# A change to a kernel

A Trainium2 kernel in Tile for eight cores. Each change is traced through the code before it is run; then its result is given, and at the end why.

## The inputs

From the reference program:

~~~python
kernel_name = 'mk_adj_resnorm_d2_adj_r2_9e34f1'
~~~

The reference program's inputs, by name, type and shape, before any split over the cores:

~~~text
x: bfloat16 [4096, 256]
adj: bfloat16 [4096, 4096]
L0_gnn_Wks: bfloat16 [8, 256, 64]
L0_gnn_Wqs: bfloat16 [8, 256, 64]
L0_gnn_Wvs: bfloat16 [8, 256, 64]
L0_gnn_Wo: bfloat16 [8, 64, 256]
L1_gnn_W_neigh: bfloat16 [256, 256]
L1_gnn_b_neigh: bfloat16 [256]
L1_gnn_W_self: bfloat16 [256, 256]
L1_gnn_b_self: bfloat16 [256]
~~~

## The kernel

This version passes the check below.

~~~python
import ml_dtypes
import numpy as np
import concourse.bass as bass
from concourse import mybir
A = mybir.AluOpType
F = mybir.ActivationFunctionType
X = mybir.AxisListType.X
BF = mybir.dt.bfloat16
F32 = mybir.dt.float32
F16 = mybir.dt.float16
U32 = mybir.dt.uint32
TA, TB = 4, 8
P = 128
NI = 4
NH = 8
NT = 32
BIG = 1.0e16
OFF = -1.0e4
CAP = 50.0
LO, HI = 1.0e-25, 1.0e20
def input_shard_spec():
    return {}
def ap_of(t, offset, pattern):
    return bass.AP(t.tensor if hasattr(t, "tensor") else t, offset, pattern)
def kernel(tc, ins, outs):
    nc = tc.nc
    x, adj = ins["x"], ins["adj"]
    Wk, Wq, Wv, Wo = (ins["L0_gnn_" + n] for n in ("Wks", "Wqs", "Wvs", "Wo"))
    Wn, bn = ins["L1_gnn_W_neigh"], ins["L1_gnn_b_neigh"]
    Ws, bs = ins["L1_gnn_W_self"], ins["L1_gnn_b_self"]
    out = outs[0]
    pid = nc.sync.partition_id()
    bfn = ml_dtypes.bfloat16
    cb = np.zeros((P, 5 * P + 2), np.float32)
    cb[:, 0:P] = np.eye(P)
    kk, mm = np.meshgrid(np.arange(P), np.arange(P), indexing="ij")
    cb[:, P:2 * P] = np.where(kk < mm, 0.0, -1.0)
    cb[:, 2 * P:3 * P] = (np.arange(P) - P)[None, :]
    cb[:, 3 * P:4 * P] = np.eye(P)
    cb[:64, 4 * P] = 1.0
    cb[64:, 4 * P + 1] = 1.0
    cb[:, 4 * P + 2:] = 1.0
    cb_d = nc.inline_tensor(cb.astype(bfn), name="cb_c")
    cf = np.zeros((P, 3 * 64), np.float32)
    cf[:, 0:32] = (np.arange(32) % TA != 0)[None, :]
    cf[:, 32:64] = (np.arange(32) % TB != 0)[None, :]
    cf[:, 64:P] = np.concatenate([np.eye(64), np.eye(64)], 0)
    cf[:, P:] = (cf[:, 64:P] - 1) * -OFF
    cf_d = nc.inline_tensor(cf, name="cf_c")
    nid_d = nc.inline_tensor(np.tile(np.arange(8, dtype=np.float32)[:, None, None], (1, P, 1)), name="nid_c")
    xr = x[:, :].rearrange("(p i c) d -> c p i d", i=NI, c=8)
    adr = adj[:, :].rearrange("(p i c) m -> c p i m", i=NI, c=8)
    from contextlib import ExitStack
    with ExitStack() as es:
        cp = es.enter_context(tc.sbuf_pool(name="consts", bufs=1))
        wp = es.enter_context(tc.sbuf_pool(name="work", bufs=2))
        inner = es.enter_context(ExitStack())
        pp = es.enter_context(tc.psum_pool(name="ps", bufs=2))
        adjp = inner.enter_context(tc.sbuf_pool(name="adjp", bufs=1))
        ohp = inner.enter_context(tc.sbuf_pool(name="ohp", bufs=4))
        ep = inner.enter_context(tc.sbuf_pool(name="ep", bufs=4))
        boff = cp.tile([P, 1], F32, name="boff")
        nc.vector.memset(boff[:], OFF)
        b01 = cp.tile([P, 1], F32, name="b01")
        nc.vector.memset(b01[:], 0.01)
        mh5 = cp.tile([P, 1], F32, name="mh5")
        nc.vector.memset(mh5[:], -0.5)
        maskT = cp.tile([P, NI, 12, 64], BF, name="maskT")
        warm = maskT[:, 0].rearrange("p u q -> p (u q)")[:, 0:512]
        nc.vector.memset(warm, 0.0)
        tab = cp.tile([P, 1], F32, name="tab")
        nc.scalar.activation(tab[:], b01[:], F.Exp)
        aT = cp.tile([P, NI, 32, 129], F16, name="aT")
        ids = cp.tile([P, 32], F32, name="ids")
        nc.gpsimd.iota(ids[:], pattern=[[1, 32]], base=-2048, channel_multiplier=32, allow_small_or_imprecise_dtypes=True)
        for i in range(NI):
            nc.gpsimd.tensor_copy(aT[:, i, :, 64], ids[:])
        xg = cp.tile([P, NI, 12, 256], BF, name="xg")
        def heat(n):
            for k in range(n):
                pw = pp.tile([P, 512], F32, name="pw", tag="z%d" % (k % 3), bufs=1)
                nc.tensor.matmul(pw[:], lhsT=warm[:, 0:P], rhs=warm, start=True, stop=True)
        heat(12)
        ao = [adjp.tile([P, 4096], BF, name="ao", bufs=4) for i in range(NI)]
        xo = cp.tile([P, NI, 256], BF, name="xo")
        wq = cp.tile([P, 2, NH, 64], BF, name="wq")
        wk = cp.tile([P, 2, NH, 64], BF, name="wk")
        wv = cp.tile([P, 2, NH, 64], BF, name="wv")
        cbt = cp.tile([P, 5 * P + 2], BF, name="cbt")
        nc.scalar.dma_start(out=cbt[:], in_=cb_d[:, :])
        def load_w(t, w):
            for a in range(2):
                nc.sync.dma_start(out=t[:, a], in_=w[:, a * P:(a + 1) * P, :].rearrange("h p k -> p h k"))
        def load_a(i):
            nc.sync.dma_start(out=ao[i][:], in_=adr[bass.ds(pid, 1), :, i, :].rearrange("c p m -> (c p) m"))
        load_a(0)
        nc.sync.dma_start(out=xo[:], in_=xr[bass.ds(pid, 1)].rearrange("c p i d -> (c p) i d"))
        load_w(wq, Wq)
        load_w(wk, Wk)
        cft = cp.tile([P, 3 * 64], F32, name="cft")
        nc.sync.dma_start(out=cft[:], in_=cf_d[:, :])
        dg16 = cp.tile([P, NI], BF, name="dg16")
        for i in range(NI):
            nc.sync.dma_start(out=dg16[:, i:i + 1], in_=bass.AP(adj, pid * 4097 + i * 8 * 4097, [[32 * 4097, P], [1, 1]]))
        load_a(1)
        load_w(wv, Wv)
        load_a(2)
        wo = cp.tile([P, 4, 256], BF, name="wo")
        nc.sync.dma_start(out=wo[:], in_=Wo[:, :, :].rearrange("(b t) k o -> (t k) b o", t=2))
        wn = cp.tile([P, 2, 256], BF, name="wn")
        ws = cp.tile([P, 2, 256], BF, name="ws")
        nc.sync.dma_start(out=wn[:], in_=Wn[:, :].rearrange("(a p) d -> p a d", p=P))
        nc.sync.dma_start(out=ws[:], in_=Ws[:, :].rearrange("(a p) d -> p a d", p=P))
        brow = cp.tile([P, 2, 256], BF, name="brow")
        nc.sync.dma_start(out=brow[0:1, 0, :], in_=bn[None, :])
        nc.sync.dma_start(out=brow[0:1, 1, :], in_=bs[None, :])
        load_a(3)
        ident, rankm, iom = cbt[:, 0:P], cbt[:, P:2 * P], cbt[:, 2 * P:3 * P]
        idsel, ones = cbt[:, 3 * P:4 * P + 2], cbt[:, 4 * P + 2:]
        def copy(k, dst, src):
            (nc.scalar.copy if k else nc.vector.tensor_copy)(dst, src)
        ring = [0]
        def bank(shape, dt, wide=True):
            tags = ("m", "z0", "sc", "m", "z1", "pk", "m", "z2") if wide else ("m",)
            ring[0] += 1
            tag = tags[ring[0] % len(tags)]
            return pp.tile(shape, dt, name="bk", tag=tag, bufs=3 if tag == "m" else 1)
        def transposes(dst, srcs, k=0, wide=True):
            for j, (d, ss) in enumerate(zip(dst, srcs)):
                pt = bank([P, len(ss), P], BF, wide)
                for e, s1 in enumerate(ss):
                    nc.tensor.transpose(pt[:, e, :], s1, ident)
                copy((j + k) % 2, d, pt[:])
        wkT = cp.tile([P, 4, 256], BF, name="wkT")
        xoT = cp.tile([P, 2, NI, P], BF, name="xoT")
        qT = cp.tile([P, 4, 512], BF, name="qT")
        qps = {}
        def head_blocks(w):
            return [[w[:, a, 2 * b:2 * b + 2, :].rearrange("p h k -> p (h k)") for a in range(2)] for b in range(4)]
        def prep_q():
            transposes([wkT[:, b].rearrange("p (a d) -> p a d", a=2) for b in range(4)], head_blocks(wk))
            transposes([xoT[:, a] for a in range(2)], [[xo[:, i, a * P:(a + 1) * P] for i in range(NI)] for a in range(2)])
            for b in range(4):
                pm = bank([P, 512], F32)
                for a in range(2):
                    nc.tensor.matmul(pm[:], lhsT=wq[:, a, 2 * b:2 * b + 2, :].rearrange("p h k -> p (h k)"),
                                     rhs=xoT[:, a].rearrange("p i q -> p (i q)"), start=(a == 0), stop=(a == 1))
                (nc.scalar.mul if b % 2 else nc.vector.tensor_scalar_mul)(qT[:, b, :], pm[:], 0.125)
        def prep_qp(i, wide=False):
            qps[i] = ep.tile([P, 2, 2, NH, 64], BF, name="qp", bufs=2)
            for a in range(2):
                pm = [bank([P, 4, P], F32, wide) for f in range(2)]
                for b in range(4):
                    for f in range(2):
                        r = slice(64 * f, 64 * f + 64)
                        nc.tensor.matmul(pm[f][:, b, :], lhsT=wkT[r, b, a * P:(a + 1) * P], rhs=qT[r, b, i * P:(i + 1) * P], start=True, stop=True)
                for f in range(2):
                    copy(f if wide else 0, qps[i][:, a, :, f::2, :].rearrange("p g h q -> p h g q"), pm[f][:].rearrange("p h (g q) -> p h g q", g=2))
                yield
        idx = cp.tile([P, NI, 12], U32, name="idx")
        over = cp.tile([P, NI], F32, name="over")
        selfm = cp.tile([P, NI, 64], F32, name="selfm")
        slots = cp.tile([P, NI, 64], BF, name="slots")
        io8 = cp.tile([P, P, 8], BF, name="io8")
        nc.vector.tensor_copy(io8[:], iom.unsqueeze(2).to_broadcast([P, P, 8]))
        def lists_t(i, wide=False):
            v = ao[i][:].rearrange("p (m t) -> p t m", t=32)
            pres = wp.tile([P, 2, 32], BF, name="pres")
            for j, t0 in enumerate(range(0, 32, 3)):
                n = min(3, 32 - t0)
                pt = bank([P, 3, 130], F32, wide)
                for e in range(n):
                    nc.tensor.matmul(pt[:, e], lhsT=v[:, t0 + e, :], rhs=idsel, start=True, stop=True)
                nc.vector.tensor_scalar_min(pres[:, :, t0:t0 + n].rearrange("p g t -> p t g"), pt[:, 0:n, P:P + 2], 1.0)
                o = bass.AP(aT[:].tensor, aT[:, i, t0, 0].offset, [list(aT[:].ap[0]), [129, n], [65, 2], [1, 64]])
                copy(j % (2 if wide else 4) != 1, o, pt[:, 0:n, 0:P].rearrange("p t (g q) -> p t g q", g=2))
                yield
            incl = wp.tile([P, 64], BF, name="incl")
            pf = pres[:].rearrange("p g t -> p (g t)")
            nc.vector.tensor_tensor_scan(incl[:], cft[:, 0:64], pf, 0.0, op0=A.mult, op1=A.add)
            ps = pp.tile([P, 512], F32, name="ps", tag="m", bufs=3)
            nc.tensor.matmul(ps[:, 0:64], lhsT=rankm, rhs=pf, start=True, stop=False)
            nc.tensor.matmul(ps[:, 0:64], lhsT=ones, rhs=incl[:], start=False, stop=True)
            nc.vector.scalar_tensor_tensor(slots[:, i, :], pf, -128.0, ps[:, 0:64], op0=A.mult, op1=A.add)
            ov = wp.tile([P, 64], F32, name="ov")
            nc.vector.tensor_tensor_reduce(ov[:], ps[:, 0:64], pf, 1.0, 0.0, op0=A.mult, op1=A.max, accum_out=over[:, i:i + 1])
            sw = wp.tile([P, 1], F32, name="sw")
            nc.vector.tensor_scalar_mul(sw[:], dg16[:, i:i + 1], float(np.log1p(-np.exp(-0.01))))
            nc.vector.scalar_tensor_tensor(selfm[:, i, :], cft[:, 64:P], sw[:], cft[:, P:], op0=A.mult, op1=A.add)
            yield
        def lists_u(i):
          for us in ([0, 1], [2, 3], [4, 5], [6, 7], [8, 9], [10, 11]) if i == 0 else ([0, 1, 2, 3], [4, 5, 6, 7], [8, 9, 10, 11]):
            pk = pp.tile([P, 4, 65], F32, name="pk", tag="pk", bufs=1)
            inA = us[0] < 8
            for e, u in enumerate(us):
                ts = [u * TA + k for k in range(TA)] if inA else [(u - 8) * TB + k for k in range(TB)]
                if not inA or e % 2 == 0:
                    oh = ohp.tile([P, P, 8], BF, name="oh")
                    col = ts[0] if inA else 32 + ts[0]
                    nc.vector.tensor_tensor(oh[:], io8[:], slots[:, i, col:col + 8].unsqueeze(1).to_broadcast([P, P, 8]), op=A.is_equal)
                for k, t in enumerate(ts):
                    nc.tensor.matmul(pk[:, e, :], lhsT=oh[:, :, t % 8], rhs=aT[:, i, t, 0:65] if inA else aT[:, i, t, 64:129],
                                     start=(k == 0), stop=(k == len(ts) - 1))
                    yield
            (m0, i0), n = (0, 64) if inA else (1, 0), len(us)
            nc.vector.tensor_scalar_add(idx[:, i, us[0]:us[0] + n], pk[:, 0:n, i0], 2048.0)
            nc.scalar.activation(maskT[:, i, us[0]:us[0] + n, :], pk[:, 0:n, m0:m0 + 64], F.Identity, bias=boff[:], scale=-OFF)
            for u in us:
                nc.gpsimd.indirect_dma_start(out=xg[:, i, u, :256], out_offset=None, in_=x[:, :],
                                             in_offset=bass.IndirectOffsetOnAxis(ap=idx[:, i, u:u + 1], axis=0))
        zTs = {}
        lsum = cp.tile([P, NI, 2, 4], F32, name="lsum")
        def bc(m):
            return m.unsqueeze(1).to_broadcast([P, NH, 64])
        pselfs, zs, xts, lastexp = {}, {}, {}, [None]
        def qrhs(a, i, g):
            return qps[i][:, a, g].rearrange("p h q -> p (h q)")
        def capped_exp(e1, sc, m, **kw):
            e0 = ep.tile([P, NH, 64], F32, name="e0", bufs=3)
            nc.vector.scalar_tensor_tensor(e0[:], sc[:].rearrange("p (h q) -> p h q", h=NH), CAP, bc(m), op0=A.min, op1=A.add)
            return nc.scalar.activation(e1[:], e0[:], F.Exp, **kw)
        def attn_self(i):
            sc = pp.tile([P, 512], F32, name="sc", tag="sc", bufs=1)
            for a in range(2):
                for g in range(2):
                    r = slice(64 * g, 64 * g + 64)
                    nc.tensor.matmul(sc[r, :], lhsT=xoT[:, a, i, r], rhs=qrhs(a, i, g), start=(a == 0), stop=(a == 1))
            pselfs[i] = ep.tile([P, NH, 64], BF, name="pself", bufs=2)
            capped_exp(pselfs[i], sc, selfm[:, i, :], bias=b01[:])
        def fetch(i, u):
            pt = pp.tile([P, 2, P], BF, name="ptx", tag="m", bufs=3)
            for a in range(2):
                nc.tensor.transpose(pt[:, a, :], xg[:, i, u, a * P:(a + 1) * P], ident)
            xts[i, u] = ep.tile([P, 2, P], BF, name="xt")
            nc.scalar.copy(xts[i, u][:], pt[:])
        def zacc(z, lhs, rhs, start, stop, r=slice(0, P)):
            for b in range(4):
                w = lhs[:, 2 * b:2 * b + 2, :].rearrange("p h q -> p (h q)")
                nc.tensor.matmul(z[b // 2][:, b % 2, :], lhsT=w, rhs=rhs, start=start and b % 2 == 0, stop=stop and b % 2 == 1)
                nc.tensor.matmul(z[2][:, b:b + 1], lhsT=w, rhs=ones[r, 0:1], start=start and b == 0, stop=stop and b == 3)
        def attn_u(i, u):
            g = 0 if u < 8 else 1
            xt = xts.pop((i, u))
            sc = pp.tile([P, 512], F32, name="sc", tag="sc", bufs=1)
            for a in range(2):
                nc.tensor.matmul(sc[:], lhsT=xt[:, a, :], rhs=qrhs(a, i, g), start=(a == 0), stop=(a == 1))
            e1 = ep.tile([P, NH, 64], BF, name="e1")
            lastexp[0] = capped_exp(e1, sc, maskT[:, i, u, :])
            return e1
        def attn_z(i, u, e1):
            g = 0 if u < 8 else 1
            if u in (0, 8):
                zs[i, g] = [pp.tile([P, 2, 256] if b < 2 else [P, 4], F32, name="z%d" % b, tag="z%d" % b, bufs=1) for b in range(3)]
                r = slice(64 * g, 64 * g + 64)
                zacc(zs[i, g], pselfs[i][r], xo[r, i, :], True, False, r)
            zacc(zs[i, g], e1, xg[:, i, u, :256], False, u in (7, 11))
            if u in (7, 11):
                finish_z(i, g)
        def finish_z(i, g):
            z = zs.pop((i, g))
            rl = wp.tile([P, 4], F32, name="rl")
            zn = ep.tile([P, 4, 256], BF, name="zn", bufs=2)
            nc.vector.tensor_scalar_max(lsum[:, i, g, :], z[2][:], 1.0e-30)
            nc.vector.reciprocal(rl[:], lsum[:, i, g, :])
            for b in range(4):
                (nc.vector.tensor_scalar_mul if b % 2 else nc.scalar.mul)(zn[:, b, :], z[b // 2][:, b % 2, :], rl[:, b:b + 1])
            r = slice(64 * g, 64 * g + 64)
            if g == 0:
                zTs[i] = ep.tile([P, 2, NH, P], BF, name="zT", bufs=2)
            for a in range(2):
                pt = pp.tile([P, 4, P], BF, name="pt", tag="m", bufs=3)
                for b in range(4):
                    nc.tensor.transpose(pt[:, b, :], zn[:, b, a * P:(a + 1) * P], ident)
                copy(a, zTs[i][:, a, :, r], pt[:].rearrange("p b (h q) -> p (b h) q", h=2))
        wnT = cp.tile([P, 2, 256], BF, name="wnT")
        wsT = cp.tile([P, 2, 256], BF, name="wsT")
        def prep_n():
            for t, w in ((wnT, wn), (wsT, ws)):
                transposes([t[:, a].rearrange("p (o d) -> p o d", o=2) for a in range(2)],
                           [[w[:, o, a * P:(a + 1) * P] for o in range(2)] for a in range(2)], wide=False)
        rdeg = cp.tile([P, NI], F32, name="rdeg")
        dsum = cp.tile([P, NI, 4], F32, name="dsum")
        def degree(i, k, behind):
            with tc.issue_after(behind.ins):
                nc.scalar.activation(ao[i][:, 1024 * k:1024 * k + 1024], ao[i][:, 1024 * k:1024 * k + 1024], F.Copy, accum_out=dsum[:, i, k:k + 1])
            if k == 3:
                nc.vector.tensor_reduce(rdeg[:, i:i + 1], dsum[:, i, :], axis=X, op=A.add)
                nc.vector.tensor_scalar_add(rdeg[:, i:i + 1], rdeg[:, i:i + 1], 1e-5)
                nc.vector.reciprocal(rdeg[:, i:i + 1], rdeg[:, i:i + 1])
        def layernorm(dst, src, dst2=None):
            st = wp.tile([P, 6], F32, name="st")
            nc.vector.bn_stats(st[:], src)
            mv = wp.tile([P, 2], F32, name="mv")
            nc.vector.bn_aggr(mv[:], st[:])
            ve = wp.tile([P, 1], F32, name="ve")
            nc.vector.tensor_scalar_add(ve[:], mv[:, 1:2], 1e-5)
            rs = wp.tile([P, 1], F32, name="rs")
            nc.gpsimd.tensor_tensor(rs[:], ve[:], mh5[:], op=A.pow)
            nc.vector.tensor_scalar(dst, src, mv[:, 0:1], rs[:], op0=A.subtract, op1=A.mult)
            if dst2 is not None:
                nc.vector.tensor_scalar(dst2, src, mv[:, 0:1], rs[:], op0=A.subtract, op1=A.mult)
        mine = cp.tile([P, NI, 256], BF, name="mine")
        x1f = cp.tile([P, NI, 256], F32, name="x1f")
        every = cp.tile([P, NI, 8, 256], BF, name="every")
        wslf = cp.tile([P, NI, 256], F32, name="wslf")
        x1T = cp.tile([P, 2, NI, P], BF, name="x1T")
        def epilogue(i, pool):
            zT = zTs.pop(i)
            po = pp.tile([P, 4, P], F32, name="po", tag="m", bufs=3)
            for b in range(4):
                for a in range(2):
                    for h in range(2):
                        nc.tensor.matmul(po[64 * h:64 * h + 64, b, :], lhsT=wv[:, a, 2 * b + h, :], rhs=zT[:, a, 2 * b + h, :], start=(a == 0), stop=(a == 1))
            oT = pool.tile([P, 4, P], BF, name="oT", bufs=2)
            nc.scalar.copy(oT[:], po[:])
            pm = pp.tile([P, 512], F32, name="pm", tag="m", bufs=3)
            for b in range(4):
                nc.tensor.matmul(pm[:, :256], lhsT=oT[:, b, :], rhs=wo[:, b, :], start=(b == 0), stop=(b == 3))
            r1 = wp.tile([P, 256], F32, name="r1")
            nc.vector.tensor_tensor(r1[:], pm[:, :256], xo[:, i, :], op=A.add)
            layernorm(mine[:, i, :], r1[:], x1f[:, i, :])
        def self_part(i):
            transposes([x1T[:, :, i, :]], [[mine[:, i, a * P:(a + 1) * P] for a in range(2)]], wide=False)
            pn = pp.tile([P, 512], F32, name="pn", tag="m", bufs=3)
            for a in range(2):
                nc.tensor.matmul(pn[:, :256], lhsT=x1T[:, a, i, :], rhs=wsT[:, a, :], start=(a == 0), stop=False)
            for k in range(2):
                nc.tensor.matmul(pn[:, :256], lhsT=ones[0:1, :], rhs=brow[0:1, k, :], start=False, stop=(k == 1))
            nc.scalar.copy(wslf[:, i, :], pn[:, :256])
        def dense(fb):
            xa = every[:].rearrange("p i c d -> p (i c) d")
            nc.sync.dma_start(out=xa, in_=x[:, :].rearrange("(t p) d -> p t d", p=P))
            xT = fb.tile([P, 2, 4096], BF, name="xT")
            for t in range(0, NT, 2):
                transposes([xT[:, a, t * P:(t + 2) * P].rearrange("p (t q) -> p t q", t=2) for a in range(2)],
                           [[xa[:, t + e, a * P:(a + 1) * P] for e in range(2)] for a in range(2)], wide=False)
            row = fb.tile([P, 1], F32, name="row")
            iot = fb.tile([P, 512], F32, name="iot")
            nc.gpsimd.iota(iot[:], pattern=[[1, 512]], base=0, channel_multiplier=-32, allow_small_or_imprecise_dtypes=True)
            nc.sync.dma_start(out=row[:], in_=nid_d[bass.ds(pid, 1)].rearrange("c p o -> (c p) o"))
            for i in range(NI):
                bias = fb.tile([P, 4096], BF, name="bias")
                nc.sync.dma_start(out=bias[:], in_=adr[bass.ds(pid, 1), :, i, :].rearrange("c p m -> (c p) m"))
                for n in range(8):
                    b = bias[:, n * 512:(n + 1) * 512]
                    eye = fb.tile([P, 512], F32, name="eye")
                    nc.vector.tensor_scalar(eye[:], iot[:], float(n * 512 - 8 * i), row[:], op0=A.add, op1=A.is_equal)
                    nc.vector.tensor_tensor(b, b, eye[:], op=A.max)
                    nc.vector.tensor_scalar(b, b, 1.0, BIG, op0=A.subtract, op1=A.mult)
                    nc.vector.scalar_tensor_tensor(b, eye[:], 0.01, b, op0=A.mult, op1=A.add)
                zTs[i] = fb.tile([P, 2, NH, P], BF, name="zTd")
                for h in range(NH):
                    r = slice(64 * (h % 2), 64 * (h % 2) + 64)
                    qh = fb.tile([P, 2, P], BF, name="qh")
                    for a in range(2):
                        pm = bank([P, 512], F32, wide=False)
                        nc.tensor.matmul(pm[:, 0:P], lhsT=wkT[r, h // 2, a * P:(a + 1) * P], rhs=qT[r, h // 2, i * P:(i + 1) * P], start=True, stop=True)
                        nc.vector.tensor_copy(qh[:, a, :], pm[:, 0:P])
                    sc = fb.tile([P, 4096], F32, name="scd")
                    for n in range(8):
                        pm = bank([P, 512], F32, wide=False)
                        for a in range(2):
                            nc.tensor.matmul(pm[:], lhsT=qh[:, a, :], rhs=xT[:, a, n * 512:(n + 1) * 512], start=(a == 0), stop=(a == 1))
                        nc.vector.tensor_tensor(sc[:, n * 512:(n + 1) * 512], pm[:], bias[:, n * 512:(n + 1) * 512], op=A.add)
                    nm = fb.tile([P, 1], F32, name="nm")
                    nc.vector.tensor_reduce(nm[:], sc[:], axis=X, op=A.max, negate=True)
                    pr = fb.tile([P, 4096], BF, name="pr")
                    l = fb.tile([P, 1], F32, name="l")
                    nc.scalar.activation(pr[:], sc[:], F.Exp, bias=nm[:], accum_out=l[:])
                    rl = fb.tile([P, 1], F32, name="rld")
                    nc.vector.reciprocal(rl[:], l[:])
                    nc.vector.tensor_scalar_mul(pr[:], pr[:], rl[:])
                    pz = [pp.tile([P, 512], F32, name="pzd", tag="z%d" % a, bufs=1) for a in range(2)]
                    for t in range(0, NT, 4):
                        prT = fb.tile([P, 4, P], BF, name="prT")
                        transposes([prT[:]], [[pr[:, (t + e) * P:(t + e + 1) * P] for e in range(4)]], wide=False)
                        for e in range(4):
                            for a in range(2):
                                nc.tensor.matmul(pz[a][:, :P], lhsT=xa[:, t + e, a * P:(a + 1) * P], rhs=prT[:, e, :], start=(t + e == 0), stop=(t + e == NT - 1))
                    for a in range(2):
                        copy(a, zTs[i][:, a, h, :], pz[a][:, :P])
                epilogue(i, fb)
                self_part(i)
            with tc.collective(replica_groups=[list(range(8))], shared_outs=[every[:]], sems=NI) as cc:
                for i in range(NI):
                    cc.remote_dma_broadcast_einops(every[:, i], mine[:, i, :], remote_sem=cc.sems[i], repeat="R p f -> S p R f")
                    cc.wait_inc(cc.sems[i], 16, acquire=[every[:, i]])
        def pull(gen, n):
            for _ in range(n):
                if next(gen, "end") == "end":
                    return
        pull(lists_t(0, wide=True), 99)
        g0 = lists_u(0)
        pull(g0, 8)
        prep_q()
        pull(prep_qp(0, wide=True), 99)
        pull(g0, 99)
        steps = [(i, u) for i in range(NI) for u in range(12)]
        for (i, u) in steps[:3]:
            fetch(i, u)
        ok = cp.tile([P, 2], BF, name="ok")
        oks = cp.tile([P, 8, 2], BF, name="oks")
        flag = cp.tile([P, 1], U32, name="flag")
        def verdict(cc):
            lf = lsum[:].rearrange("p i g b -> p (i g b)")
            v = wp.tile([P, 36], F32, name="v", bufs=1)
            nc.vector.tensor_scalar(v[:, 0:32], lf, LO, None, op0=A.is_ge)
            nc.vector.scalar_tensor_tensor(v[:, 0:32], lf, HI, v[:, 0:32], op0=A.is_le, op1=A.mult)
            nc.vector.tensor_scalar(v[:, 32:36], over[:], 127.5, None, op0=A.is_le)
            nc.vector.tensor_reduce(ok[:, 0:1], v[:], axis=X, op=A.min)
            nc.vector.tensor_copy(ok[:, 1:2], ok[:, 0:1])
            cc.remote_dma_broadcast_einops(oks[:], ok[:], remote_sem=cc.sems[NI], repeat="R p f -> S p R f")
            cc.wait_inc(cc.sems[NI], 16, acquire=[oks[:]])
        with tc.collective(replica_groups=[list(range(8))], shared_outs=[every[:], oks[:]], sems=NI + 1) as cc:
            def send(i):
                cc.remote_dma_broadcast_einops(every[:, i], mine[:, i, :], remote_sem=cc.sems[i], repeat="R p f -> S p R f")
                cc.wait_inc(cc.sems[i], 16, acquire=[every[:, i]])
            e1s = {}
            for k, (i, u) in enumerate(steps):
                if u == 0:
                    more = i + 1 < NI
                    gt, gu, gq = (lists_t(i + 1), lists_u(i + 1), prep_qp(i + 1)) if more else [iter(())] * 3
                    attn_self(i)
                if k + 3 < len(steps):
                    fetch(*steps[k + 3])
                e1s[k] = attn_u(i, u)
                if k > 1:
                    attn_z(*steps[k - 2], e1s.pop(k - 2))
                if u < 3:
                    pull(gt, 4)
                else:
                    pull(gu, 8)
                if 6 <= u < 8:
                    pull(gq, 1)
                if u == 11:
                    pull(gu, 99)
                if i == 0 and u == 10:
                    prep_n()
                if u == 4 and i > 0:
                    epilogue(i - 1, ep)
                    send(i - 1)
                if u == 9 and i > 0:
                    self_part(i - 1)
            attn_z(*steps[-2], e1s.pop(len(steps) - 2))
            attn_z(*steps[-1], e1s.pop(len(steps) - 1))
            epilogue(NI - 1, ep)
            send(NI - 1)
            verdict(cc)
            for i in range(NI):
                for k in range(4):
                    degree(i, k, lastexp[0])
        self_part(NI - 1)
        inner.close()
        lp = es.enter_context(tc.sbuf_pool(name="late", bufs=1))
        def all_verdicts():
            pv = pp.tile([P, 512], F32, name="pv", tag="m", bufs=3)
            nc.tensor.matmul(pv[:, 0:16], lhsT=ones, rhs=oks[:].rearrange("p r f -> p (r f)"), start=True, stop=True)
            mn = wp.tile([P, 1], F32, name="mn", bufs=1)
            nc.vector.tensor_reduce(mn[:], pv[:, 0:16], axis=X, op=A.min)
            nc.vector.tensor_scalar(flag[:], mn[:], 127.5, None, op0=A.is_lt)
        hT = cp.tile([P, 2, 512], BF, name="hT")
        mine2 = cp.tile([P, NI, 256], BF, name="mine2")
        every2 = lp.tile([P, NI, 8, 256], BF, name="every2")
        outr = out[:, :].rearrange("(p i c) d -> i p c d", i=NI, c=8)
        def gather_tiles(pz, i2, f):
            for c in range(8):
                t = c + 8 * i2
                o = bass.AP(aT[:].tensor, aT[:, 2 * f, t, 0].offset, [list(aT[:].ap[0]), [32 * 129, 2], [65, 2], [1, 64]])
                for a in range(2):
                    nc.tensor.matmul(pz[f][a][:, 0:256].rearrange("p (i g q) -> p i g q", i=2, g=2), lhsT=every[:, i2, c, a * P:(a + 1) * P],
                                     rhs=o, start=(i2 == 0 and c == 0), stop=(i2 == 3 and c == 7))
        def second_layer():
            pz = [[pp.tile([P, 512], F32, name="pz", tag=("z0", "z1", "z2", "pk")[2 * f + a], bufs=1) for a in range(2)] for f in range(2)]
            for i2 in range(3):
                for f in range(2):
                    gather_tiles(pz, i2, f)
            with tc.collective(replica_groups=[list(range(8))], shared_outs=[every2[:]], sems=NI) as cc:
                for i in range(NI):
                    if i % 2 == 0:
                        gather_tiles(pz, 3, i // 2)
                        for a in range(2):
                            copy(a, hT[:, a, i * P:(i + 2) * P], pz[i // 2][a][:, 0:256])
                    pn = pp.tile([P, 512], F32, name="pn", tag="sc", bufs=1)
                    for a in range(2):
                        nc.tensor.matmul(pn[:, :256], lhsT=hT[:, a, i * P:(i + 1) * P], rhs=wnT[:, a, :], start=(a == 0), stop=(a == 1))
                    hn = wp.tile([P, 256], F32, name="hn")
                    nc.vector.scalar_tensor_tensor(hn[:], pn[:, :256], rdeg[:, i:i + 1], wslf[:, i, :], op0=A.mult, op1=A.add)
                    r2 = wp.tile([P, 256], F32, name="r2")
                    nc.vector.scalar_tensor_tensor(r2[:], hn[:], 0.0, x1f[:, i, :], op0=A.max, op1=A.add)
                    layernorm(mine2[:, i, :], r2[:])
                    cc.remote_dma_broadcast_einops(every2[:, i], mine2[:, i, :], remote_sem=cc.sems[i], repeat="R p f -> S p R f")
                    cc.wait_inc(cc.sems[i], 16, acquire=[every2[:, i]])
                    if i == 0:
                        first_post()
            for i in range(NI):
                nc.sync.dma_start(out=outr[i], in_=every2[:, i])
        first_post = all_verdicts
        second_layer()
        first_post = lambda: None
        unsafe = nc.values_load(flag[0:1, 0:1], min_val=0, max_val=1)
        with tc.If(unsafe != 0):
            with tc.sbuf_pool(name="dense", bufs=1) as fb:
                dense(fb)
            second_layer()
~~~

## The check

Each version is built for the chip and then run in the instruction-level simulator with its race detector on. The run must end, and the outputs must be finite and agree with the reference within bounds. A version can fail by a data race, a semaphore race, a deadlock, NaN or inf, wrong values, a read of memory that it has not written, or a refusal by the build. The simulator fills memory that was never written with NaN and refuses most reads of bytes that still belong to an earlier tile. Tile gives a tile its slot at its first write; tiles of one tag take their slots in the order in which the code first writes them, while other ready work may be reordered; a deadlock over slots is found when the kernel is built.

## Change 1, to the kernel above

~~~diff
--- before.py
+++ after.py
@@ -15,7 +15,7 @@
 NH = 8
 NT = 32
 BIG = 1.0e16
-OFF = -1.0e4
+OFF = -8192.0
 CAP = 50.0
 LO, HI = 1.0e-25, 1.0e20
 def input_shard_spec():
@@ -70,18 +70,18 @@
         nc.vector.memset(warm, 0.0)
         tab = cp.tile([P, 1], F32, name="tab")
         nc.scalar.activation(tab[:], b01[:], F.Exp)
-        aT = cp.tile([P, NI, 32, 129], F16, name="aT")
+        aT = cp.tile([P, NI, 32, 130], F16, name="aT")
         ids = cp.tile([P, 32], F32, name="ids")
         nc.gpsimd.iota(ids[:], pattern=[[1, 32]], base=-2048, channel_multiplier=32, allow_small_or_imprecise_dtypes=True)
         for i in range(NI):
-            nc.gpsimd.tensor_copy(aT[:, i, :, 64], ids[:])
+            nc.gpsimd.tensor_copy(aT[:, i, :, 0:130:129], ids[:].unsqueeze(2).to_broadcast([P, 32, 2]))
         xg = cp.tile([P, NI, 12, 256], BF, name="xg")
         def heat(n):
             for k in range(n):
                 pw = pp.tile([P, 512], F32, name="pw", tag="z%d" % (k % 3), bufs=1)
                 nc.tensor.matmul(pw[:], lhsT=warm[:, 0:P], rhs=warm, start=True, stop=True)
         heat(12)
-        ao = [adjp.tile([P, 4096], BF, name="ao", bufs=4) for i in range(NI)]
+        ao = [adjp.tile([P, 4096], BF, name="ao", bufs=3) for i in range(NI)]
         xo = cp.tile([P, NI, 256], BF, name="xo")
         wq = cp.tile([P, 2, NH, 64], BF, name="wq")
         wk = cp.tile([P, 2, NH, 64], BF, name="wk")
@@ -172,8 +172,7 @@
                 for e in range(n):
                     nc.tensor.matmul(pt[:, e], lhsT=v[:, t0 + e, :], rhs=idsel, start=True, stop=True)
                 nc.vector.tensor_scalar_min(pres[:, :, t0:t0 + n].rearrange("p g t -> p t g"), pt[:, 0:n, P:P + 2], 1.0)
-                o = bass.AP(aT[:].tensor, aT[:, i, t0, 0].offset, [list(aT[:].ap[0]), [129, n], [65, 2], [1, 64]])
-                copy(j % (2 if wide else 4) != 1, o, pt[:, 0:n, 0:P].rearrange("p t (g q) -> p t g q", g=2))
+                copy(j % (2 if wide else 4) != 1, aT[:, i, t0:t0 + n, 1:129], pt[:, 0:n, 0:P])
                 yield
             incl = wp.tile([P, 64], BF, name="incl")
             pf = pres[:].rearrange("p g t -> p (g t)")
@@ -199,10 +198,10 @@
                     col = ts[0] if inA else 32 + ts[0]
                     nc.vector.tensor_tensor(oh[:], io8[:], slots[:, i, col:col + 8].unsqueeze(1).to_broadcast([P, P, 8]), op=A.is_equal)
                 for k, t in enumerate(ts):
-                    nc.tensor.matmul(pk[:, e, :], lhsT=oh[:, :, t % 8], rhs=aT[:, i, t, 0:65] if inA else aT[:, i, t, 64:129],
+                    nc.tensor.matmul(pk[:, e, :], lhsT=oh[:, :, t % 8], rhs=aT[:, i, t, 0:65] if inA else aT[:, i, t, 65:130],
                                      start=(k == 0), stop=(k == len(ts) - 1))
                     yield
-            (m0, i0), n = (0, 64) if inA else (1, 0), len(us)
+            (m0, i0), n = (1, 0) if inA else (0, 64), len(us)
             nc.vector.tensor_scalar_add(idx[:, i, us[0]:us[0] + n], pk[:, 0:n, i0], 2048.0)
             nc.scalar.activation(maskT[:, i, us[0]:us[0] + n, :], pk[:, 0:n, m0:m0 + 64], F.Identity, bias=boff[:], scale=-OFF)
             for u in us:
@@ -272,21 +271,12 @@
                 for b in range(4):
                     nc.tensor.transpose(pt[:, b, :], zn[:, b, a * P:(a + 1) * P], ident)
                 copy(a, zTs[i][:, a, :, r], pt[:].rearrange("p b (h q) -> p (b h) q", h=2))
-        wnT = cp.tile([P, 2, 256], BF, name="wnT")
-        wsT = cp.tile([P, 2, 256], BF, name="wsT")
+        wns = cp.tile([P, 2, 512], BF, name="wns")
         def prep_n():
-            for t, w in ((wnT, wn), (wsT, ws)):
-                transposes([t[:, a].rearrange("p (o d) -> p o d", o=2) for a in range(2)],
+            for k, w in enumerate((wn, ws)):
+                transposes([wns[:, a, 256 * k:256 * k + 256].rearrange("p (o d) -> p o d", o=2) for a in range(2)],
                            [[w[:, o, a * P:(a + 1) * P] for o in range(2)] for a in range(2)], wide=False)
         rdeg = cp.tile([P, NI], F32, name="rdeg")
-        dsum = cp.tile([P, NI, 4], F32, name="dsum")
-        def degree(i, k, behind):
-            with tc.issue_after(behind.ins):
-                nc.scalar.activation(ao[i][:, 1024 * k:1024 * k + 1024], ao[i][:, 1024 * k:1024 * k + 1024], F.Copy, accum_out=dsum[:, i, k:k + 1])
-            if k == 3:
-                nc.vector.tensor_reduce(rdeg[:, i:i + 1], dsum[:, i, :], axis=X, op=A.add)
-                nc.vector.tensor_scalar_add(rdeg[:, i:i + 1], rdeg[:, i:i + 1], 1e-5)
-                nc.vector.reciprocal(rdeg[:, i:i + 1], rdeg[:, i:i + 1])
         def layernorm(dst, src, dst2=None):
             st = wp.tile([P, 6], F32, name="st")
             nc.vector.bn_stats(st[:], src)
@@ -301,9 +291,15 @@
                 nc.vector.tensor_scalar(dst2, src, mv[:, 0:1], rs[:], op0=A.subtract, op1=A.mult)
         mine = cp.tile([P, NI, 256], BF, name="mine")
         x1f = cp.tile([P, NI, 256], F32, name="x1f")
-        every = cp.tile([P, NI, 8, 256], BF, name="every")
         wslf = cp.tile([P, NI, 256], F32, name="wslf")
-        x1T = cp.tile([P, 2, NI, P], BF, name="x1T")
+        yg = cp.tile([P, NI, 9, 258], BF, name="yg")
+        last = cp.tile([P, 8, 258], BF, name="last")
+        nc.gpsimd.memset(yg[:, :, :, 256:258], 1.0)
+        nc.gpsimd.memset(last[:, :, 256:258], 1.0)
+        y_d = [nc.dram_tensor("y_d%d" % i, [4096, 256], BF) for i in range(3)]
+        y_r = [y_d[i][:, :].rearrange("(p i c) f -> i p c f", i=NI, c=8)[i] for i in range(3)]
+        for i in (1, 2):
+            nc.sync.dma_start(out=y_d[i][2048:2049, :], in_=x[2048:2049, :])
         def epilogue(i, pool):
             zT = zTs.pop(i)
             po = pp.tile([P, 4, P], F32, name="po", tag="m", bufs=3)
@@ -318,17 +314,19 @@
                 nc.tensor.matmul(pm[:, :256], lhsT=oT[:, b, :], rhs=wo[:, b, :], start=(b == 0), stop=(b == 3))
             r1 = wp.tile([P, 256], F32, name="r1")
             nc.vector.tensor_tensor(r1[:], pm[:, :256], xo[:, i, :], op=A.add)
-            layernorm(mine[:, i, :], r1[:], x1f[:, i, :])
-        def self_part(i):
-            transposes([x1T[:, :, i, :]], [[mine[:, i, a * P:(a + 1) * P] for a in range(2)]], wide=False)
+            xb = wp.tile([P, 256], BF, name="xb")
+            layernorm(xb[:], r1[:], x1f[:, i, :])
+            xbT = wp.tile([P, 2, P], BF, name="xbT")
+            transposes([xbT[:]], [[xb[:, a * P:(a + 1) * P] for a in range(2)]], wide=False)
             pn = pp.tile([P, 512], F32, name="pn", tag="m", bufs=3)
             for a in range(2):
-                nc.tensor.matmul(pn[:, :256], lhsT=x1T[:, a, i, :], rhs=wsT[:, a, :], start=(a == 0), stop=False)
+                nc.tensor.matmul(pn[:], lhsT=xbT[:, a, :], rhs=wns[:, a, :], start=(a == 0), stop=False)
             for k in range(2):
-                nc.tensor.matmul(pn[:, :256], lhsT=ones[0:1, :], rhs=brow[0:1, k, :], start=False, stop=(k == 1))
-            nc.scalar.copy(wslf[:, i, :], pn[:, :256])
+                nc.tensor.matmul(pn[:, 256:512], lhsT=ones[0:1, :], rhs=brow[0:1, k, :], start=False, stop=(k == 1))
+            nc.vector.tensor_copy(mine[:, i, :], pn[:, 0:256])
+            nc.scalar.copy(wslf[:, i, :], pn[:, 256:512])
         def dense(fb):
-            xa = every[:].rearrange("p i c d -> p (i c) d")
+            xa = yg[:].rearrange("p i u d -> p (i u d)")[:, 0:8192].rearrange("p (t d) -> p t d", d=256)
             nc.sync.dma_start(out=xa, in_=x[:, :].rearrange("(t p) d -> p t d", p=P))
             xT = fb.tile([P, 2, 4096], BF, name="xT")
             for t in range(0, NT, 2):
@@ -341,6 +339,7 @@
             for i in range(NI):
                 bias = fb.tile([P, 4096], BF, name="bias")
                 nc.sync.dma_start(out=bias[:], in_=adr[bass.ds(pid, 1), :, i, :].rearrange("c p m -> (c p) m"))
+                nc.vector.tensor_reduce(rdeg[:, i:i + 1], bias[:], axis=X, op=A.add)
                 for n in range(8):
                     b = bias[:, n * 512:(n + 1) * 512]
                     eye = fb.tile([P, 512], F32, name="eye")
@@ -380,11 +379,12 @@
                     for a in range(2):
                         copy(a, zTs[i][:, a, h, :], pz[a][:, :P])
                 epilogue(i, fb)
-                self_part(i)
-            with tc.collective(replica_groups=[list(range(8))], shared_outs=[every[:]], sems=NI) as cc:
+            with tc.collective(replica_groups=[list(range(8))], shared_outs=[y_all], sems=NI) as cc:
                 for i in range(NI):
-                    cc.remote_dma_broadcast_einops(every[:, i], mine[:, i, :], remote_sem=cc.sems[i], repeat="R p f -> S p R f")
-                    cc.wait_inc(cc.sems[i], 16, acquire=[every[:, i]])
+                    cc.remote_dma_broadcast_einops(y_all[:, i], mine[:, i, :], remote_sem=cc.sems[i], repeat="R p f -> S p R f")
+                    cc.wait_inc(cc.sems[i], 16, acquire=[y_all[:, i]])
+        y_all = yg[:].rearrange("p i u d -> p (i u d)")[:, 0:8192].rearrange("p (i c d) -> p i c d", c=8, d=256)
+        every2 = xg[:].rearrange("p i u d -> p (i u d)")[:, 0:8192].rearrange("p (i c d) -> p i c d", c=8, d=256)
         def pull(gen, n):
             for _ in range(n):
                 if next(gen, "end") == "end":
@@ -398,23 +398,37 @@
         steps = [(i, u) for i in range(NI) for u in range(12)]
         for (i, u) in steps[:3]:
             fetch(i, u)
-        ok = cp.tile([P, 2], BF, name="ok")
-        oks = cp.tile([P, 8, 2], BF, name="oks")
-        flag = cp.tile([P, 1], U32, name="flag")
-        def verdict(cc):
-            lf = lsum[:].rearrange("p i g b -> p (i g b)")
-            v = wp.tile([P, 36], F32, name="v", bufs=1)
-            nc.vector.tensor_scalar(v[:, 0:32], lf, LO, None, op0=A.is_ge)
-            nc.vector.scalar_tensor_tensor(v[:, 0:32], lf, HI, v[:, 0:32], op0=A.is_le, op1=A.mult)
-            nc.vector.tensor_scalar(v[:, 32:36], over[:], 127.5, None, op0=A.is_le)
-            nc.vector.tensor_reduce(ok[:, 0:1], v[:], axis=X, op=A.min)
-            nc.vector.tensor_copy(ok[:, 1:2], ok[:, 0:1])
-            cc.remote_dma_broadcast_einops(oks[:], ok[:], remote_sem=cc.sems[NI], repeat="R p f -> S p R f")
-            cc.wait_inc(cc.sems[NI], 16, acquire=[oks[:]])
-        with tc.collective(replica_groups=[list(range(8))], shared_outs=[every[:], oks[:]], sems=NI + 1) as cc:
+        with tc.collective(replica_groups=[list(range(8))], shared_outs=[r for r in y_r] + [last[:, :, 0:256]], sems=NI) as cc:
             def send(i):
-                cc.remote_dma_broadcast_einops(every[:, i], mine[:, i, :], remote_sem=cc.sems[i], repeat="R p f -> S p R f")
-                cc.wait_inc(cc.sems[i], 16, acquire=[every[:, i]])
+                dst = y_r[i] if i < 3 else last[:, :, 0:256]
+                cc.remote_dma_broadcast_einops(dst, mine[:, i, :], remote_sem=cc.sems[i], repeat="R p f -> S p R f")
+            def receive(i):
+                cc.wait_inc(cc.sems[i], 16, acquire=[y_r[i] if i < 3 else last[:, :, 0:256]])
+            def y_gathers(i, j):
+                for k, u in enumerate((2 * i, 2 * i + 1, 8 + i)):
+                    nc.gpsimd.indirect_dma_start(out=yg[:, j, 3 * i + k, :256], out_offset=None, in_=y_d[i][:, :],
+                                                 in_offset=bass.IndirectOffsetOnAxis(ap=idx[:, j, u:u + 1], axis=0))
+                    yield
+            def all_gathers():
+                receive(0)
+                for i, j in ((0, 0), (0, 1), (0, 2), (1, 0), (1, 1), (0, 3), (1, 2), (1, 3), (2, 0), (2, 1), (2, 2), (2, 3)):
+                    if (i, j) == (1, 0):
+                        receive(1)
+                    if (i, j) == (2, 0):
+                        receive(2)
+                    yield from y_gathers(i, j)
+            gy = all_gathers()
+            quota = {}
+            for u in range(8, 12):
+                quota[1, u] = 1
+            for u in range(0, 5):
+                quota[2, u] = 1
+            for u in range(7, 12):
+                quota[2, u] = 1
+            for u in range(0, 5):
+                quota[3, u] = 2
+            for u in range(6, 12):
+                quota[3, u] = 2
             e1s = {}
             for k, (i, u) in enumerate(steps):
                 if u == 0:
@@ -439,66 +453,83 @@
                 if u == 4 and i > 0:
                     epilogue(i - 1, ep)
                     send(i - 1)
-                if u == 9 and i > 0:
-                    self_part(i - 1)
+                pull(gy, quota.get((i, u), 0))
+                if u == 11:
+                    nc.vector.tensor_scalar(maskT[:, i], maskT[:, i], -1.0 / OFF, 1.0, op0=A.mult, op1=A.add)
             attn_z(*steps[-2], e1s.pop(len(steps) - 2))
             attn_z(*steps[-1], e1s.pop(len(steps) - 1))
             epilogue(NI - 1, ep)
             send(NI - 1)
-            verdict(cc)
-            for i in range(NI):
-                for k in range(4):
-                    degree(i, k, lastexp[0])
-        self_part(NI - 1)
+            pull(gy, 99)
+            receive(NI - 1)
         inner.close()
-        lp = es.enter_context(tc.sbuf_pool(name="late", bufs=1))
+        ok = cp.tile([P, 2], BF, name="ok")
+        oks = cp.tile([P, 8, 2], BF, name="oks")
+        flag = cp.tile([P, 1], U32, name="flag")
+        def verdict(cc):
+            lf = lsum[:].rearrange("p i g b -> p (i g b)")
+            v = wp.tile([P, 36], F32, name="v", bufs=1)
+            nc.vector.tensor_scalar(v[:, 0:32], lf, LO, None, op0=A.is_ge)
+            nc.vector.scalar_tensor_tensor(v[:, 0:32], lf, HI, v[:, 0:32], op0=A.is_le, op1=A.mult)
+            nc.vector.tensor_scalar(v[:, 32:36], over[:], 127.5, None, op0=A.is_le)
+            nc.vector.tensor_reduce(ok[:, 0:1], v[:], axis=X, op=A.min)
+            nc.vector.tensor_copy(ok[:, 1:2], ok[:, 0:1])
+            cc.remote_dma_broadcast_einops(oks[:], ok[:], remote_sem=cc.sems[NI], repeat="R p f -> S p R f")
+            cc.wait_inc(cc.sems[NI], 16, acquire=[oks[:]])
         def all_verdicts():
             pv = pp.tile([P, 512], F32, name="pv", tag="m", bufs=3)
             nc.tensor.matmul(pv[:, 0:16], lhsT=ones, rhs=oks[:].rearrange("p r f -> p (r f)"), start=True, stop=True)
             mn = wp.tile([P, 1], F32, name="mn", bufs=1)
             nc.vector.tensor_reduce(mn[:], pv[:, 0:16], axis=X, op=A.min)
             nc.vector.tensor_scalar(flag[:], mn[:], 127.5, None, op0=A.is_lt)
-        hT = cp.tile([P, 2, 512], BF, name="hT")
         mine2 = cp.tile([P, NI, 256], BF, name="mine2")
-        every2 = lp.tile([P, NI, 8, 256], BF, name="every2")
         outr = out[:, :].rearrange("(p i c) d -> i p c d", i=NI, c=8)
-        def gather_tiles(pz, i2, f):
-            for c in range(8):
-                t = c + 8 * i2
-                o = bass.AP(aT[:].tensor, aT[:, 2 * f, t, 0].offset, [list(aT[:].ap[0]), [32 * 129, 2], [65, 2], [1, 64]])
-                for a in range(2):
-                    nc.tensor.matmul(pz[f][a][:, 0:256].rearrange("p (i g q) -> p i g q", i=2, g=2), lhsT=every[:, i2, c, a * P:(a + 1) * P],
-                                     rhs=o, start=(i2 == 0 and c == 0), stop=(i2 == 3 and c == 7))
-        def second_layer():
-            pz = [[pp.tile([P, 512], F32, name="pz", tag=("z0", "z1", "z2", "pk")[2 * f + a], bufs=1) for a in range(2)] for f in range(2)]
-            for i2 in range(3):
-                for f in range(2):
-                    gather_tiles(pz, i2, f)
-            with tc.collective(replica_groups=[list(range(8))], shared_outs=[every2[:]], sems=NI) as cc:
+        def accs():
+            return [pp.tile([P, 512], F32, name="po", tag=("z0", "z1", "z2", "pk")[i], bufs=1) for i in range(NI)]
+        def list_tiles(po, i):
+            for k in range(3):
+                for j in range(3):
+                    u = 2 * k + j if j < 2 else 8 + k
+                    r = slice(0, 64) if j < 2 else slice(64, P)
+                    nc.tensor.matmul(po[r, 0:257], lhsT=maskT[:, i, u, :], rhs=yg[:, i, 3 * k + j, 0:257], start=(k == 0 and j == 0), stop=False)
+        def adj_tile(i, t):
+            return aT[:, i, t, 1:129]
+        def finish(po, i, deg):
+            dg = wp.tile([P, 1], F32, name="dg")
+            nc.vector.tensor_scalar_add(dg[:], deg, 1e-5)
+            rd = wp.tile([P, 1], F32, name="rd")
+            nc.vector.reciprocal(rd[:], dg[:])
+            hn = wp.tile([P, 256], F32, name="hn")
+            nc.vector.scalar_tensor_tensor(hn[:], po[:, :256], rd[:], wslf[:, i, :], op0=A.mult, op1=A.add)
+            r2 = wp.tile([P, 256], F32, name="r2")
+            nc.vector.scalar_tensor_tensor(r2[:], hn[:], 0.0, x1f[:, i, :], op0=A.max, op1=A.add)
+            layernorm(mine2[:, i, :], r2[:])
+        def exchange(post, check):
+            with tc.collective(replica_groups=[list(range(8))], shared_outs=[every2] + ([oks[:]] if check else []), sems=NI + check) as cc:
                 for i in range(NI):
-                    if i % 2 == 0:
-                        gather_tiles(pz, 3, i // 2)
-                        for a in range(2):
-                            copy(a, hT[:, a, i * P:(i + 2) * P], pz[i // 2][a][:, 0:256])
-                    pn = pp.tile([P, 512], F32, name="pn", tag="sc", bufs=1)
-                    for a in range(2):
-                        nc.tensor.matmul(pn[:, :256], lhsT=hT[:, a, i * P:(i + 1) * P], rhs=wnT[:, a, :], start=(a == 0), stop=(a == 1))
-                    hn = wp.tile([P, 256], F32, name="hn")
-                    nc.vector.scalar_tensor_tensor(hn[:], pn[:, :256], rdeg[:, i:i + 1], wslf[:, i, :], op0=A.mult, op1=A.add)
-                    r2 = wp.tile([P, 256], F32, name="r2")
-                    nc.vector.scalar_tensor_tensor(r2[:], hn[:], 0.0, x1f[:, i, :], op0=A.max, op1=A.add)
-                    layernorm(mine2[:, i, :], r2[:])
+                    post(i)
                     cc.remote_dma_broadcast_einops(every2[:, i], mine2[:, i, :], remote_sem=cc.sems[i], repeat="R p f -> S p R f")
+                    if i == 1 and check:
+                        verdict(cc)
                     cc.wait_inc(cc.sems[i], 16, acquire=[every2[:, i]])
-                    if i == 0:
-                        first_post()
             for i in range(NI):
                 nc.sync.dma_start(out=outr[i], in_=every2[:, i])
-        first_post = all_verdicts
-        second_layer()
-        first_post = lambda: None
+        po = accs()
+        for i in range(NI):
+            list_tiles(po[i], i)
+        def post_lists(i):
+            for c in range(8):
+                nc.tensor.matmul(po[i][:, 0:257], lhsT=adj_tile(i, c + 24), rhs=last[:, c, 0:257], start=False, stop=(c == 7))
+            finish(po[i], i, po[i][:, 256:257])
+        exchange(post_lists, 1)
+        all_verdicts()
         unsafe = nc.values_load(flag[0:1, 0:1], min_val=0, max_val=1)
         with tc.If(unsafe != 0):
             with tc.sbuf_pool(name="dense", bufs=1) as fb:
                 dense(fb)
-            second_layer()
+            pd = accs()
+            def post_dense(i):
+                for t in range(NT):
+                    nc.tensor.matmul(pd[i][:, 0:256], lhsT=adj_tile(i, t), rhs=y_all[:, t // 8, t % 8, :], start=(t == 0), stop=(t == NT - 1))
+                finish(pd[i], i, rdeg[:, i:i + 1])
+            exchange(post_dense, 0)
~~~

### Trace

1. Hunks in order.
 - `OFF` becomes -8192: touches `boff`, `cf`, `maskT`.
 - `aT` goes to 130 columns, with ids in columns 0 and 129. `ao` goes to 3 slots.
 - `lists_t` copies to columns 1:129. `lists_u` slices 0:65 or 65:130, and `m0,i0` swap.
 - `wnT`/`wsT` become `wns`. `degree` and `dsum` go.
 - `every` and `x1T` become `yg`, `last` and DRAM `y_d`, with row 2048 prefilled in `y_d[1]` and `y_d[2]`.
 - `epilogue` also forms y = x1·Wn and the self part (`xb`, `xbT`, `pn` of 512 columns, tag "m").
 - `dense` reuses `yg`. `every2` aliases `xg`.
 - The first collective sends to `y_r[i]`/`last`. `y_gathers` fill `yg`, and `maskT` is rescaled at u=11.
 - The second layer becomes `accs`, `list_tiles`, `post_lists`, `exchange`, in banks z0, z1, z2, pk.

2. Mask arithmetic. `F.Identity, bias=boff, scale=-OFF` gives 8192·a − 8192, so 0 or -8192, both exact in bf16. The rescale multiplies by 1/8192 and adds 1, giving 1 or 0. It is emitted at u=11 after `attn_u(i, 11)`, the last reader of the additive mask for that i; `attn_z` reads no mask. Ordered as needed.

3. aT columns. The slice `0:130:129` names columns 0 and 129. Group A takes 0:65: id at 0, mask at 1, matching (1, 0). Group B takes 65:130: mask at 0, id at 64, matching (0, 64). The fp16 start at column 1 is 2-byte aligned, and the Trainium skill's SBUF page requires only a multiple of the element size. Legal.

4. Can `ao` with three slots lock up? `load_a(3)` needs the release of `ao[0]`, whose only readers are now the transposes in `lists_t(0)`. Those need `cbt` (scalar queue), and the remainder of `lists_t(0)` needs `cft` and `dg16`, both queued on sync ahead of `load_a(3)`. `degree`, the late reader, is gone. No cycle appears.

5. Space. Constants: aT +256, yg +18576, last +4128, every −16384, x1T −2048, hT −2048, dsum −64, which is +2416 bytes. Two work tags add about 2 KiB and `ao` gives back 8192. The late 16 KiB pool also vanishes. Peak falls.

6. Which rows does `y_gathers` read? Node id is 32p + t with t = 8i + c. For i=0, u = 0, 1 cover tiles 0..7 and u = 8 covers 0..7; for i=2, u = 4, 5 and 10 cover 16..23. Each list stays in `y_r[i]`. Empty slots yield id 0 + 2048 = row 2048 = 64·32 + 0, which lies in chunk i=0. `y_d[0]` gets it from the exchange, while `y_d[1]` and `y_d[2]` get it from `x[2048:2049, :]`. So the masked rows are finite. How a DRAM tensor made by `nc.dram_tensor` is tracked for order is not printed.

7. Gather quotas: 4+5+5+10+12 = 36 = 12 pairs × 3. The first 9 end at (2,4). The tenth, at (2,7), calls `receive(1)`, after `send(1)` at (2,4). After 24, at (3,4), the next is at (3,6) with `receive(2)`, after `send(2)` at (3,4). The first pull is at (1,8), after `send(0)` at (1,4). For (0,3), the sixteenth gather comes at (3,0), when `idx[:, 3]` is finished. Waits follow sends, one semaphore per chunk, 16 each.

8. `epilogue` bank. `pn[:]` starts at a=0 over 512 columns, then biases add to 256:512. No matmul that writes columns 0:256 has a stop; the last bias matmul, on 256:512 of the same bank, has it, and on hardware the Trainium skill's PSUM page measures no effect of `last_mm`. `prep_n` at (0,10) precedes the first use of `wns` at (1,4). Four allocations of tag "m" each have a consumer ahead of the next need. No fault.

9. `list_tiles`, for `po[0]` in bank z0, first trips:
 - k=0, j=0: u=0, r = 0:64, `start=(k == 0 and j == 0)` is True. Output `po[0:64, 0:257]`.
 - k=0, j=1: u=1, r = 0:64, start False: adds.
 - k=0, j=2: u=8, r = `slice(64, P)`, start False. This is the first write of this tile on partitions 64..127.
 - Middle trip k=1, j=2: u=9, partitions 64..127, start False. Last, k=2, j=2: u=10, False again.
 - `post_lists` adds 8 matmuls on all 128 partitions, all `start=False`.
 Question: does the True of j=0 clear partitions 64..127 too? The PSUM page says `first_mm` clears the bank over the 32-partition quadrants the matmul writes; with M=64 at partition 0 those are quadrants 0 and 1. Quadrants 2 and 3 keep their bits.

10. What bits are there? Bank z0 last held `z[0]` of (3, 1): `zacc` wrote `[P, 2, 256]` over all 128 partitions, so columns 0..511 have bits set in all four quadrants. Evacuation by VectorE or ScalarE leaves bits alone, and `accs` issues no memset. So the u=8 matmul adds to the old attention sums in partitions 64..127, columns 0..256. Bank z1 is the same. In z2 the last start cleared the bank and columns 0..3 were set again. In pk, columns of the last 4×65 packing are set, subject to each slice's own start clearing. `po[0]` and `po[1]` are hit in full.

11. Could something rescue it? Other half-bank code, `attn_self` and the `po` of `epilogue`, starts each half itself: `start=(a == 0)` inside the loop over g or h. `zacc` omits start only in partitions that its earlier matmul cleared. Nothing comparable covers quadrants 2 and 3 here. The stale sums reach `po[i][:, 256:257]` (degree) and `po[:, :256]`, then `finish`, `mine2` and the output. This is certain on every schedule, as z0 must be released by the z tile before `po[0]` is written.

12. How does it show? An accumulating matmul with set bits reads its destination. Those bytes were last written under the earlier z tile, and this tile never wrote them. The simulator follows the bits and refuses reads of bytes that belong to an earlier tile. If it does not count the accumulate as such a read, finite wrong values result.

13. Remaining places. `every2` over `xg`: it is declared in `shared_outs` of a later collective; the entry handshake's lines are not printed. `verdict` uses `cc.sems[NI]`, with `sems=NI + check` = 5. `y_all` needs 8192 of 9288 elements in `yg`. `post_dense` starts at t=0 over all 128 partitions, so it is sound.

14. Weighing. The missing start on partitions 64..127 is the one definite fault, met at the first j=2 matmul. The forecast is a read, by accumulation, of another tile's PSUM data, with wrong values as the nearest alternative.

Verdict before the run: it reads memory that it has not written, or goes out of bounds (chance of passing: 14 in 100).

### Result

The version read memory that it had not written, or went out of bounds.

~~~text
concourse.bass_interp.WorkerFailure: Worker process crashed during simulation: 1 (exit code 1), 2 (exit code 1), 3 (exit code 1), 4 (exit code 1), 7 (exit code 1), 8 (exit code 1)
Worker 1 raised RuntimeError: Attempt to read data for psum tensor po_2768 (id: 265) accessed memory that's potentially conflicting with
- pk_2060 (line 192, id: 204)
(The other workers' errors are in this exception's `raised`, and on stderr.)
~~~

## Trying a fix

Steps 9 and 12 found this fault. `po_2768` is `po[3]`, the one accumulator with tag "pk"; `pk_2060` is the earlier tile of that bank, from line 192. The `j == 2` matmul on partitions 64 to 127 needs its own start at `k == 0`.

~~~diff
--- before.py
+++ after.py
@@ -492,5 +492,5 @@
                     u = 2 * k + j if j < 2 else 8 + k
                     r = slice(0, 64) if j < 2 else slice(64, P)
-                    nc.tensor.matmul(po[r, 0:257], lhsT=maskT[:, i, u, :], rhs=yg[:, i, 3 * k + j, 0:257], start=(k == 0 and j == 0), stop=False)
+                    nc.tensor.matmul(po[r, 0:257], lhsT=maskT[:, i, u, :], rhs=yg[:, i, 3 * k + j, 0:257], start=(k == 0 and j != 1), stop=False)
         def adj_tile(i, t):
             return aT[:, i, t, 1:129]
~~~

Each half of every accumulator now begins with an overwrite of columns 0 to 256, and the second start reaches only the upper two quadrants, so the sums of the lower half survive. The additions of `post_lists` then find both halves written. Space and counts stay the same. The first fault may have hidden a race on the DRAM tensors `y_d` or on `every2` over `xg`; neither shows in the code, so passing is likelier than not. Chance of passing: 77 in 100.

The patched version passed the check.

The patched version passed, so the message is gone and no second fault appeared on this check; it was not run on a chip. The patch cures the fault: the added start gives the upper half of each accumulator its own overwrite and leaves the lower half alone. It adds no order and gives up nothing of the change. One line serves all four accumulators, and the code shows no other place to mend.

## Why change 1 failed

The Trainium skill's PSUM page states the deciding rule: `first_mm` clears bits over the bank only in the 32-partition quadrants written. Before the change, `gather_tiles` wrote all 128 partitions with every matmul, so its single start covered the whole accumulator.

A chip would be harmed by the same rule: on partitions 64 to 127, stale sums would enter all 257 columns of `po[0]` and `po[1]`, columns 0 to 3 of `po[2]` and 62 columns of `po[3]`, column 256, the degree, included, without any error.

The trace in hindsight. The forecast was right. Steps 9 and 10 decided it, and both hold.

Steps 10 and 11 put the weight on banks z0 and z1, whereas the message names the pk bank. Step 10 had listed pk too, "subject to each slice's own start clearing". The last packing has four slices of 65 columns, and the start of the fourth clears the bits of the first three, which leaves columns 195 to 259 set. The result settles step 12's doubt: the simulator does treat an accumulate onto set bits as a read of the earlier tile.

Steps 6 and 13 rested partly on unseen lines for the DRAM tensors and the collective's entry; the patched version's pass shows no failure there in the simulator.

To carry over. When separate matmuls feed different partitions of one PSUM accumulator, check that a start reaches every 32-partition quadrant before anything is summed there, or that the region was set to zero first, since on trn2 a start clears only the quadrants it writes.
